# A change to a kernel

A Trainium2 kernel in raw Bass. Each change is traced through the code before it is run; then its result is given, and at the end why.

## The inputs

From the reference program:

~~~python
kernel_name = 'mk_vit_tower_cls_d2_tok_img256_r4_68784e'
~~~

The reference program's inputs, by name, type and shape:

~~~text
x: float32 [128, 1, 96, 96]
cls_tok: float32 [1, 1, 64]
L0_tok_W: float32 [7, 64]
L0_tok_b: float32 [64]
L0_attn_base_phases: float32 [2048, 64]
L0_attn_Wk1: float32 [64, 64]
L0_attn_bk1: float32 [64]
L0_attn_Wk2: float32 [64, 32]
L0_attn_bk2: float32 [32]
L0_attn_Wq1: float32 [64, 64]
L0_attn_bq1: float32 [64]
L0_attn_Wq2: float32 [64, 32]
L0_attn_bq2: float32 [32]
L0_attn_Wvc: float32 [64, 64]
L0_attn_bvc: float32 [64]
L0_attn_Wvp: float32 [64, 64]
L0_attn_bvp: float32 [64]
L0_attn_Wg1: float32 [64, 16]
L0_attn_bg1: float32 [16]
L0_attn_Wg2: float32 [16, 2]
L0_attn_bg2: float32 [2]
L0_attn_ln_g: float32 [64]
L0_attn_ln_b: float32 [64]
L0_attn_Wo: float32 [64, 64]
L0_attn_bo: float32 [64]
L0_ffn_Wg: float32 [8, 64]
L0_ffn_bg: float32 [8]
L0_ffn_W1: float32 [8, 256, 64]
L0_ffn_b1: float32 [8, 256]
L0_ffn_W2: float32 [8, 64, 256]
L0_ffn_b2: float32 [8, 64]
L1_attn_nu_log: float32 [64]
L1_attn_theta_log: float32 [64]
L1_attn_gamma_log: float32 [64]
L1_attn_B_re: float32 [64, 64]
L1_attn_B_im: float32 [64, 64]
L1_attn_C_re: float32 [64, 64]
L1_attn_C_im: float32 [64, 64]
L1_ffn_ln1_w: float32 [64]
L1_ffn_ln2_w: float32 [64]
L1_ffn_wq: float32 [64, 64]
L1_ffn_wk: float32 [32, 64]
L1_ffn_wv: float32 [32, 64]
L1_ffn_wo: float32 [64, 64]
L1_ffn_router_w: float32 [8, 64]
L1_ffn_w1: float32 [8, 170, 64]
L1_ffn_w2: float32 [8, 64, 170]
L1_ffn_w3: float32 [8, 170, 64]
~~~

## The kernel

This version passes the check below. Parts that the changes do not touch are left out, as marked.

~~~python
import numpy as np
import concourse.bass as bass
from concourse import mybir
from contextlib import ExitStack
F32 = mybir.dt.float32
F32R = mybir.dt.float32r
ALU = mybir.AluOpType
ACT = mybir.ActivationFunctionType
AX = mybir.AxisListType
B = 128
D = 64
L = 65
T = 5
NT = L // T
TOK = T * B
HALF = TOK // 2
E = 8
# ... lines 18 to 20 left out
GRID = 8
# ... lines 22 to 48 left out
        self.eng, self.sem, self.total, self.k, self.i, self.per = eng, sem, 0, 0, 0, 0
    def enter(self, i, per):
        self.i, self.per, self.k = i, per, 0
    def leave(self, steps):
        assert self.k == self.per, (self.k, self.per)
        self.total, self.i, self.k, self.per = self.total + steps * self.per, 0, 0, 0
# ... lines 55 to 67 left out
def norm_statistics(dve, chain, src, cen, sq, stats, rstd_asked, eps=EPS_LN):
# ... lines 69 to 74 left out
    dve.tensor_scalar(var, var, 1.0 / D, eps, ALU.mult, ALU.add).then_inc(rstd_asked, 1)
NORM_LINKS = 5
def over_width(per_token):
    return per_token.unsqueeze(2).to_broadcast([B, T, D])
def rstd_step(pool, stats, minus_half, rstd_asked, rstd_ready, n):
    pool.wait_ge(rstd_asked, n)
    pool.tensor_tensor(stats[:, 2, :], stats[:, 1, :], minus_half[:, 0:T], ALU.pow).then_inc(rstd_ready, 1)
# ... lines 82 to 97 left out
def columns(widths):
    out, at = {}, 0
# ... lines 100 to 103 left out
def tokenizer(nc, x, dram_early, dram_middle, dram_late, early, middle, late, h, minus_half, nT, late_in):
# ... lines 105 to 109 left out
    with ExitStack() as ctx:
# ... lines 111 to 129 left out
        with nc.Block() as block:
# ... lines 131 to 182 left out
            def _(act):
# ... lines 184 to 188 left out
                for half in range(2):
                    act.wait_ge(cols_mm, half + 1)
                    act.copy(Z[:, half * 512:(half + 1) * 512], psZ[:, half * 512:(half + 1) * 512]).then_inc(cols_out, 1)
# ... lines 192 to 220 left out
def project0(nc, early, c, h, n_all, minus_half, nT, phi, gate_diff):
    NG = 16
    with ExitStack() as ctx:
        room = Room(nc, ctx, "project0")
        sb, ps = room.sb, room.ps
        cen, stats = [sb(f"cen{k}", [B, T, D]) for k in range(3)], [sb(f"stats{k}", [B, 3, T]) for k in range(3)]
# ... lines 227 to 237 left out
        def at(t, g):
            return t[:, g * TOK:(g + 1) * TOK]
        with nc.Block() as block:
# ... lines 241 to 246 left out
            def _(dve):
                chain = Chain(dve, step)
                def centre(g):
# ... lines 250 to 253 left out
                    dve.tensor_tensor(cen[g % 3][:, :, :], tile, over_width(mean), ALU.subtract).then_inc(cen_set, 1)
                def variance(g):
# ... lines 256 to 258 left out
                    dve.tensor_scalar(var, var, 1.0 / D, EPS_LN, ALU.mult, ALU.add).then_inc(rstd_asked, 1)
                def normalise(g):
                    dve.wait_ge(rstd, g + 1)
                    dve.tensor_tensor(n_all[:, g * T:(g + 1) * T, :], cen[g % 3][:, :, :], over_width(stats[g % 3][:, 2, :]),
                                      ALU.mult).then_inc(n_set, 1)
# ... lines 264 to 301 left out
            def _(act):
                def square(g):
                    act.wait_ge(cen_set, g + 1)
                    need(act, rstd_asked, g)
                    act.activation(sq[:, :, :], cen[g % 3][:, :, :], ACT.Square).then_inc(sq_set, 1)
                def keep_norm(g):
                    act.wait_ge(T_mm, g + 1)
                    act.copy(at(nT, g)[0:D, :], psT[:, 0:TOK]).then_inc(nT_set, 1)
# ... lines 310 to 334 left out
            def _(pe):
                def transposes(g):
                    pe.wait_ge(n_set, g + 1)
                    need(pe, nT_set, g)
                    for t in range(T):
                        last = pe.transpose(psT[:, t * B:(t + 1) * B], n_all[:, g * T + t, :], early[:, c["ident"]])
                    last.then_inc(T_mm, 1)
# ... lines 342 to 354 left out
                def second_layer(g):
# ... lines 356 to 358 left out
                    for half in range(2):
                        for x in range(2):
                            rows = slice(D * x, D * x + D)
                            last = pe.matmul(psB[D * half:D * half + D, x, :], early[rows, c["wkq2"]][:, rows],
                                             hidden[rows, :, HALF_B * half:HALF_B * half + HALF_B], start=True, stop=True)
# ... lines 364 to 383 left out
def content0(nc, early, c, h, n_all, nT, phi, gate_diff, gates, cs, cs_diag):
    HB = BG // 2
    with ExitStack() as ctx:
# ... lines 387 to 396 left out
        (c_blank, c_step, c_feat, c_nTb, c_V, c_val, c_S, c_score, c_O, c_out, c_ang, c_cs, c_tanh, c_tab, moved_set, added) = room.sems(
            "blank step feat nTb V val S score O out ang cs tanh tab moved added")
        def group(x, i):
            return phi[:, x, :].rearrange("p (t b) -> p t b", b=HALF_B)[:, :, i * HB:(i + 1) * HB]
        with nc.Block() as block:
            @block.gpsimd
            def _(pool):
# ... lines 404 to 406 left out
                for g in range(NT):
                    need(pool, added, g)
                    tokens = slice(g * T, (g + 1) * T)
                    pool.tensor_tensor(n_all[:, tokens, :], n_all[:, tokens, :],
                                       early[:, c["bo0"]].unsqueeze(1).to_broadcast([B, T, D]), ALU.add).then_inc(moved_set, 1)
# ... lines 412 to 415 left out
            def _(act):
# ... lines 417 to 422 left out
                def values(i):
                    act.wait_ge(c_V, i + 1)
                    need(act, c_O, i)
                    act.copy(val[0:L, :, :], psV[:, :, :]).then_inc(c_val, 1)
# ... lines 427 to 437 left out
            def _(pe):
# ... lines 439 to 444 left out
                def scores(i):
                    pe.wait_ge(c_feat, i * 2 + 2)
                    need(pe, c_score, i * 2)
                    for j in range(HB):
                        for half in range(2):
                            rows = slice(D * half, D * half + D)
                            last = pe.matmul(psS[:, half, j * L:(j + 1) * L], kf[i % 2][rows, j, :], qf[i % 2][rows, j, :],
# ... lines 452 to 472 left out
            def _(dve):
# ... lines 474 to 481 left out
                def turn_back(k):
# ... lines 483 to 485 left out
                    tokens = slice(k * T, (k + 1) * T)
                    dve.tensor_tensor(cs_diag[:, tokens, :], early[:, c["stack2"]].unsqueeze(1).to_broadcast([128, T, D]),
                                      cs_norm[:, tokens].unsqueeze(2).to_broadcast([128, T, D]), ALU.mult).then_inc(c_tab, 1)
# ... lines 489 to 492 left out
                def weigh_scores(i):
                    dve.wait_ge(c_S, i + 1)
                    need(dve, c_O, i)
                    for k in range(2):
                        dve.tensor_tensor(score[0:L, k * HB:(k + 1) * HB, :],
                                          psS[:, k, 0:HB * L].rearrange("s (b t) -> s b t", t=L),
                                          early[0:L, c["causal0"]].unsqueeze(1).to_broadcast([L, HB, L]),
# ... lines 500 to 517 left out
def combine0(nc, early, c, h, nT, phi, gates, cs, cs_diag, late_in):
    W = 8
    TILES = [(0, 1)] + [(1 + W * k, W) for k in range((L - 1) // W)]
    N = len(TILES)
    with ExitStack() as ctx:
# ... lines 523 to 527 left out
        cen, stats = [sb(f"cen{k}", [B, W, D]) for k in range(2)], [sb(f"stats{k}", [B, 3, W]) for k in range(2)]
# ... lines 529 to 534 left out
        (step, half_set, P_mm, z_set, Q_mm, C_mm, con_set, pos_set, mix_set, cen_set, sq_set, rstd_asked, rstd, normed_set,
         N_mm, NT_set, W_mm, added) = room.sems(
            "step half_set P_mm z_set Q_mm C_mm con_set pos_set mix_set cen_set sq_set rstd_asked rstd normed_set "
            "N_mm NT_set W_mm added")
        ident = early[:, c["ident"]]
        def over(x, n):
            return x[:, 0:n].unsqueeze(2).to_broadcast([B, n, D])
        with nc.Block() as block:
            @block.gpsimd
            def _(pool):
                pool.memset(halves[:, :], -0.5).then_inc(half_set, 1)
                pool.wait_ge(half_set, 1)
                for g, (t0, n) in enumerate(TILES):
                    pool.wait_ge(rstd_asked, g + 1)
                    pool.tensor_tensor(stats[g % 2][:, 2, 0:n], stats[g % 2][:, 1, 0:n], halves[:, 0:n], ALU.pow).then_inc(rstd, 1)
                pool.wait_ge(late_in, 32)
            @block.vector
            def _(dve):
                chain = Chain(dve, step)
                def sums(g):
                    t0, n = TILES[g]
# ... lines 556 to 558 left out
                    for k in range(n):
                        values, turn = psP[:, k * B:(k + 1) * B], cs[:, t0 + k:t0 + k + 1]
# ... lines 561 to 570 left out
                def mixing(g):
                    t0, n = TILES[g]
                    mean = stats[g % 2][:, 0, :]
# ... lines 574 to 580 left out
                def variance(g):
                    n = TILES[g][1]
                    var = stats[g % 2][:, 1, 0:n]
                    dve.wait_ge(sq_set, g + 1)
                    chain.link(dve.tensor_reduce(var, sq[:, 0:n, :], axis=AX.X, op=ALU.add))
                    dve.tensor_scalar(var, var, 1.0 / D, EPS_LN, ALU.mult, ALU.add).then_inc(rstd_asked, 1)
                def normalise(g):
                    n = TILES[g][1]
                    dve.wait_ge(rstd, g + 1)
                    need(dve, N_mm, g - 1)
                    dve.tensor_tensor(normed[g % 2][:, 0:n, :], cen[g % 2][:, 0:n, :], over(stats[g % 2][:, 2, :], n),
                                      ALU.mult).then_inc(normed_set, 1)
                def residual(g):
                    t0, n = TILES[g]
                    dve.wait_ge(W_mm, g + 1)
                    dve.tensor_tensor(h[:, t0:t0 + n, :], h[:, t0:t0 + n, :], psW[0][:, 0:n, :], ALU.add).then_inc(added, 1)
# ... lines 597 to 609 left out
            def _(act):
                def gated(g, psum, side, into, done):
                    t0, n = TILES[g]
                    for k in range(n):
                        ins = act.activation(into[g % 2][:, k, :], psum[:, k, :], ACT.Copy,
                                             scale=gates[:, side, t0 + k:t0 + k + 1])
# ... lines 616 to 624 left out
                def turned(g):
# ... lines 626 to 628 left out
                    rows, pairs = (slice(0, D), 1) if n == 1 else (slice(0, 128), n // 2)
                    act.activation(normedT[g % 2][rows, 0:pairs, :].rearrange("p k b -> p (k b)"), psN[rows, 0:pairs * B],
                                   ACT.Identity, bias=early[rows, c["lnb"]], scale=early[rows, c["lng"]]).then_inc(NT_set, 1)
                def square(g):
                    n = TILES[g][1]
                    act.wait_ge(cen_set, g + 1)
                    need(act, rstd_asked, g)
# ... lines 636 to 648 left out
            def _(pe):
                def position_values(g):
                    t0, n = TILES[g]
                    need(pe, z_set, g)
                    for begin in range(0, n * B, 512):
                        m = min(512, n * B - begin)
                        last = pe.matmul(psP[:, begin:begin + m], early[:, c["wvp"]],
                                         nT[:, t0 * B + begin:t0 * B + begin + m], start=True, stop=True)
                    last.then_inc(P_mm, 1)
                def contents(g):
                    t0, n = TILES[g]
                    need(pe, con_set, g)
                    for k in range(n):
                        for half in range(2):
                            rows = slice(D * half, D * half + D)
                            last = pe.matmul(psC[0][rows, k, :], phi[rows, 0, (t0 + k) * HALF_B:(t0 + k + 1) * HALF_B],
                                             ident[rows, rows], start=True, stop=True)
                    last.then_inc(C_mm, 1)
                def positions(g):
                    t0, n = TILES[g]
                    pe.wait_ge(z_set, g + 1)
                    need(pe, pos_set, g - 1)
                    for k in range(n):
                        last = pe.matmul(psQ[g % 2][:, k, :], z[g % 2][:, k, :], cs_diag[:, t0 + k, :], start=True, stop=True)
                    last.then_inc(Q_mm, 1)
                def turn(g):
# ... lines 675 to 677 left out
                    if n == 1:
                        last = pe.transpose(psN[0:D, 0:B], normed[g % 2][:, 0, :], ident)
                    else:
                        for k in range(n // 2):
                            last = pe.transpose(psN[:, k * B:(k + 1) * B],
                                                normed[g % 2][:, 2 * k:2 * k + 2, :].rearrange("b t d -> b (t d)"), ident)
# ... lines 684 to 711 left out
def top_two(dve, chain, val, room, descend, big):
    eq, ranked, left, best, first, second, m1, m2 = room
    for at, (values, place, top) in enumerate(((val, first, m1), (left, second, m2))):
        over = lambda x: x.unsqueeze(2).to_broadcast([B, T, E])
        yield from chain.spread(dve.tensor_reduce(top, values, axis=AX.X, op=ALU.max))
        yield from chain.spread(dve.tensor_tensor(eq, values, over(top), ALU.is_equal))
        yield from chain.spread(dve.tensor_tensor(ranked, eq, descend, ALU.mult))
        yield from chain.spread(dve.tensor_reduce(best, ranked, axis=AX.X, op=ALU.max))
        yield from chain.spread(dve.tensor_tensor(place, ranked, over(best), ALU.is_equal))
        if at == 0:
# ... lines 722 to 735 left out
def moe(nc, layer, late, early, src, resid, out, minus_half):
# ... lines 737 to 739 left out
    PAIRS = E // 2
# ... lines 741 to 746 left out
    col_of, piece_ends, at = {}, [], 0
    for p in range(PAIRS):
        for kind in range(KINDS):
            for chunk in chunks[p]:
                col_of[kind, chunk] = at
                at += SPLIT
        piece_ends.append(at)
    assert at == NUP
# ... lines 755 to 775 left out
    with ExitStack() as ctx:
# ... lines 777 to 779 left out
        nrm = sb("nrm_twice", [B, T, 2, D])
        cen, sq, stats = sb("cen", [B, T, D]), sb("sq", [B, T, D]), sb("stats", [B, 3, T])
# ... lines 782 to 784 left out
        scaled = sb("scaled", [B, T, E * D])
        sum4, sum2, sum1 = sb("sum4", [B, T, 4 * D]), sb("sum2", [B, T, 2 * D]), sb("sum1", [B, T, D])
        weights = sb("weights", [B, L, E])
        small = {k: sb("r_" + k, [B, T, E]) for k in "val eq ranked left first second d prob".split()}
        tiny = {k: sb("r_" + k, [B, T]) for k in "m0 m1 m2 best diff ex den rec w2 sum".split()}
        psU = [ps(f"psU{k}", 128, HALF) for k in range(4 if layer == 0 else 5)]
        psY = ps("psY", 128, 1024)[:, :].rearrange("p (x n) -> p x n", x=2)[:, :, 0:HALF]
        MBANKS = 2 - layer
        psM = ps("psM", 128, MBANKS * 512)
        LOGITS_AT = TOK if layer == 0 else 128
        logits_ps = psM[:, LOGITS_AT:LOGITS_AT + T * E].rearrange("b (t e) -> b t e", e=E)
        (step, rstd_asked, rstd, n_set, twice_set, T_mm, nTr_set, L_mm,
         L_read, exp_asked, exp_set, routed, up_mm, gate_mm, hid_act, hid_dve, down_mm, y_out, out_mm, scaled_set,
         summed, added, stored, pool_step, act_taken, silu_table) = room.sems(
            "step rstd_asked rstd n_set twice_set T_mm nTr_set L_mm "
# ... lines 800 to 805 stand in the diff
                need(eng, hid_dve, g * DVE_PER + (dve_upto[u] - (DVE_PER if u < 0 else 0)))
            else:
                need(eng, hid_act, g * ACT_PER + (act_upto[u] - (ACT_PER if u < 0 else 0)))
        def wait_ring(eng, g, u):
            need(eng, down_mm, g * PAIRS + (units[u][0] - 1))
        if layer == 0:
            LOGITS, DOWN = (0, 2), 4
            OUTS = [(0, 7), (1, 2), (1, 7), (2, 2), (2, 6)]
            TURN = [(3, 2)]
            WEIGH = [(0, 7), (1, 3), (1, 7), (2, 3), (2, 7)]
            TWICE, KEEP, EXP = (1, 5), [(3, 2)], (3, 0)
            NORM_STEPS, ASK_STEPS, END_STEPS = 5, TOP_TWO_LINKS, 5
            SLOTS = {(0, 4): "aannnnnn", (1, 4): "naaaaaa", (2, 4): "aaaaaaa", (3, 4): "eeeeee"}
        else:
            LOGITS, DOWN = (0, 0), 1
            OUTS = [(0, 3), (1, 0), (1, 3), (2, 0), (2, 2)]
            TURN = [(3, 1), (3, 3)]
            WEIGH = OUTS
            TWICE, KEEP, EXP = (1, 3), [(3, 1), (3, 3)], (0, 3)
            NORM_STEPS, ASK_STEPS, END_STEPS = 2, 1, 18
            SLOTS = {(0, 1): "aaaannn", (1, 1): "neeeeee", (2, 1): "eeeeee", (3, 1): "eeeeeee"}
        def places():
            return [(p, k, first_of[p] + k) for p in range(PAIRS) for k in range(2 * len(chunks[p]))]
        with nc.Block() as block:
            @block.gpsimd
            def _(pool):
                chain = Chain(pool, pool_step)
                def deviation(g):
                    rstd_step(pool, stats, minus_half, rstd_asked, rstd, g + 1)
# ... lines 835 to 854 left out
                    chain.leave(1)
            @block.sync
            def _(sp):
                if layer == 1:
                    with sp.Fori(0, NT) as g:
                        sp.wait_ge(added, g + 1)
                        sp.dma_start(out[:, bass.ds(g * T, T), :], resid[:, bass.ds(g * T, T), :]).then_inc(stored, 16)
                    sp.wait_ge(stored, 16 * NT)
            @block.scalar
            def _(act):
                def second_copy(g):
                    act.wait_ge(n_set, g + 1)
                    act.copy(nrm[:, :, 1, :], nrm[:, :, 0, :]).then_inc(twice_set, 1)
                def keep_transposed(g, slot, part):
                    t0, t1 = TURNS[part]
                    act.wait_ge(T_mm, g * len(TURNS) + (part + 1))
                    take_waits(act, act_taken)
                    into, turned = nTr[slot][:, t0 * B:t1 * B], psM[:, 0:(t1 - t0) * B]
                    if layer == 0:
                        act.copy(into, turned).then_inc(nTr_set, 1)
                    else:
                        act.activation(into, turned, ACT.Copy, scale=late[:, c["ln2"]]).then_inc(nTr_set, 1)
                def exponentials(g):
# ... lines 878 to 882 left out
                def read_y(g, slot, p):
# ... lines 884 to 886 left out
                    dst = y[slot][:, p, :].rearrange("d (x n) -> d x n", x=2)
                    if layer == 0:
                        ins = act.activation(dst, psY, ACT.Identity, bias=late[:, c["b2"]][:, p:p + 1])
                    else:
                        ins = act.copy(dst, psY)
# ... lines 892 to 905 left out
                def body(g, slot, before, front):
                    for p, k, u in places():
                        evict(g, u)
                        if layer == 1 and front and (p, k) == KEEP[0]:
                            keep_transposed(g + 1, 1 - slot, 0)
                        if k == DOWN:
                            if p > 0:
                                read_y(g, slot, p - 1)
                            elif before:
                                read_y(g - 1, 1 - slot, PAIRS - 1)
                        if layer == 0 and front and (p, k) == KEEP[0]:
                            keep_transposed(g + 1, 1 - slot, 0)
                        if layer == 1 and front and (p, k) == KEEP[1]:
                            keep_transposed(g + 1, 1 - slot, 1)
                        if front and (p, k) == TWICE:
                            second_copy(g + 1)
                        if (p, k) == EXP:
                            exponentials(g)
                if layer == 1:
                    act.activation(sil[0][:, 0:1], late[:, c["ln2"]], ACT.Silu).then_inc(silu_table, 1)
                    act.wait_ge(silu_table, 1)
                second_copy(0)
                for part in range(len(TURNS)):
                    keep_transposed(0, 0, part)
                over_bodies(act, body)
                body(NT - 1, 0, True, False)
                read_y(NT - 1, 0, PAIRS - 1)
            @block.vector
            def _(dve):
                chain = Chain(dve, step)
                def norm(g):
                    tile = src[:, bass.ds(g * T, T), :]
                    mean, var = stats[:, 0, :], stats[:, 1, :]
                    if layer == 0:
                        yield from chain.spread(dve.tensor_reduce(mean, tile, axis=AX.X, op=ALU.add))
                        yield from chain.spread(dve.tensor_scalar(mean, mean, 1.0 / D, None, ALU.mult))
                        yield from chain.spread(dve.tensor_tensor(cen[:, :, :], tile, over_width(mean), ALU.subtract))
                        tile = cen[:, :, :]
                    yield from chain.spread(dve.tensor_tensor(sq[:, :, :], tile, tile, ALU.mult))
                    yield from chain.spread(dve.tensor_reduce(var, sq[:, :, :], axis=AX.X, op=ALU.add))
                    dve.tensor_scalar(var, var, 1.0 / D, EPS_LN if layer == 0 else EPS_RMS, ALU.mult, ALU.add).then_inc(rstd_asked, 1)
                    yield
                    dve.wait_ge(rstd, g + 1)
                    need(dve, T_mm, g * len(TURNS))
                    dve.tensor_tensor(nrm[:, :, 0, :], tile, over_width(stats[:, 2, :]), ALU.mult).then_inc(n_set, 1)
                    yield
                descend = early[:, ec["descend"]].rearrange("b (t e) -> b t e", e=E)
                S = {k: v[:, :, :] for k, v in small.items()}
                V = {k: v[:, :] for k, v in tiny.items()}
                def over(x):
                    return x.unsqueeze(2).to_broadcast([B, T, E])
                def ask_routing(g):
                    dve.wait_ge(L_mm, g + 1)
                    if layer == 0:
                        dve.tensor_tensor(S["val"], logits_ps, late[:, c["gbias0"]].unsqueeze(1).to_broadcast([B, T, E]),
# ... lines 961 to 1006 left out
                def weigh(g, t):
# ... lines 1008 to 1011 left out
                    dve.tensor_tensor(scaled[:, t, :].rearrange("b (e d) -> b e d", e=E),
                                      psM[:, bank:bank + E * D].rearrange("b (e d) -> b e d", e=E),
                                      weights[:, bass.ds(g * T + t, 1), :].squeeze(1).unsqueeze(2).to_broadcast([B, E, D]),
# ... lines 1015 to 1028 left out
                def body(g, slot, before, front):
                    work = {"a": ask_routing(g), "e": end_routing(g)}
                    if front:
# ... lines 1032 to 1049 left out
                over_bodies(dve, body, chain, NORM_STEPS + ASK_STEPS + END_STEPS)
                chain.enter(0, ASK_STEPS + END_STEPS)
                body(NT - 1, 0, True, False)
                chain.leave(1)
                for t in range(T):
                    weigh(NT - 1, t)
            @block.tensor
            def _(pe):
                def transposes(g, part):
                    t0, t1 = TURNS[part]
                    pe.wait_ge(twice_set, g + 1)
                    need(pe, L_read, g)
                    if part == 0:
                        need(pe, scaled_set, (g - 1) * T)
# ... lines 1064 to 1071 stand in the diff
                    need(pe, scaled_set, (g - 1) * T)
                    for t in range(T):
                        at = LOGITS_AT + t * E
                        last = pe.matmul(psM[:, at:at + E], nTr[slot][0:D, t * B:(t + 1) * B], late[0:D, gate_cols],
                                         start=True, stop=True)
                    last.then_inc(L_mm, 1)
                def up(g, slot, u):
                    p, half, chunk = units[u]
                    if u == 0 or layer == 1 and half == 1 and units[u - 1][1] == 0:
                        pe.wait_ge(nTr_set, g * len(TURNS) + (half + 1 if layer == 1 else 1))
# ... lines 1082 to 1091 left out
                    for x, (psum, col, done) in enumerate(turns):
                        rows, at = slice(D * x, D * x + D), up_cols.start + col
                        pe.matmul(psum[:, 0:HALF], late[rows, at:at + SPLIT], nTr[slot][rows, half * HALF:(half + 1) * HALF],
# ... lines 1095 to 1102 left out
                    for half, side, u, block_at, start, stop in downs(p):
                        last = pe.matmul(psY[64 * side:64 * side + 64, half, :], w[:, block_at, :], hid[hid_of[u]][:, :],
                                         start=start, stop=stop)
                    last.then_inc(down_mm, 1)
                def token_major(g, slot, t):
                    if t == 0:
                        pe.wait_ge(y_out, (g + 1) * PAIRS)
# ... lines 1110 to 1116 stand in the diff
                        if layer == 1 or k % 2 == 0:
                            up(g, slot, u)
                        if (p, k) == LOGITS:
                            logits(g, slot)
                        if layer == 1 and front and (p, k) == TURN[0]:
                            transposes(g + 1, 0)
                        if k == DOWN:
# ... lines 1124 to 1127 left out
                        if before:
                            for t in range(T):
                                if OUTS[t] == (p, k):
                                    if t == 0:
                                        pe.wait_ge(L_read, g + 1)
                                    token_major(g - 1, 1 - slot, t)
                        if layer == 0 and front and (p, k) == TURN[0]:
                            transposes(g + 1, 0)
                        if layer == 1 and front and (p, k) == TURN[1]:
# ... lines 1137 to 1144 left out
def recurrence(nc, late, early, h, minus_half):
    c, ec = columns(LATE)[0], columns(EARLY)[0]
    W = 2 * D
    with ExitStack() as ctx:
# ... lines 1149 to 1154 left out
        into, through, last_through = sb("into", [128, 3 * W]), sb("through", [128, T * D]), sb("last_through", [128, D])
        n_tile, nT = [sb(f"n_tile{k}", [B, T, D]) for k in range(2)], [sb(f"nT{k}", [128, 3, B]) for k in range(2)]
        cen, stats = [sb(f"cen{k}", [B, T, D]) for k in range(3)], [sb(f"stats{k}", [B, 3, T]) for k in range(3)]
# ... lines 1158 to 1161 left out
        (step, exps, ang_set, trig_set, tg_set, part_set, lam_set, in_set, out_mm, out_set, into_mm, into_set, through_mm,
         through_set, zeros, cen_set, sq_set, rstd_asked, rstd, n_set, T_mm, nT_set, S_mm, s_set, Y_mm, added) = room.sems(
            "step exps ang_set trig_set tg_set part_set lam_set in_set out_mm out_set into_mm into_set through_mm "
            "through_set zeros cen_set sq_set rstd_asked rstd n_set T_mm nT_set S_mm s_set Y_mm added")
        ident = early[:, ec["ident"]]
        powers = early[:, ec["descend"]][:, E - T:E]
        with nc.Block() as block:
            @block.gpsimd
            def _(pool):
# ... lines 1171 to 1175 left out
                for g in range(NT):
                    rstd_step(pool, stats[g % 3], minus_half, rstd_asked, rstd, g + 1)
            @block.scalar
            def _(act):
                def square(g):
                    act.wait_ge(cen_set, g + 1)
                    need(act, rstd_asked, g)
                    act.activation(sq[:, :, :], cen[g % 3][:, :, :], ACT.Square).then_inc(sq_set, 1)
                def keep_transposed(g):
                    act.wait_ge(T_mm, g + 1)
                    need(act, Y_mm, g - 1)
                    need(act, S_mm, g - 1)
                    act.copy(nT[g % 2][:, :, :].rearrange("p k b -> p (k b)"), psT[g % 2][:, 0:3 * B]).then_inc(nT_set, 1)
                def keep_state(g):
                    act.wait_ge(S_mm, g + 1)
                    need(act, Y_mm, g)
                    act.copy(s[g % 2][:, :], psS[g % 2][:, 0:B]).then_inc(s_set, 1)
# ... lines 1193 to 1214 left out
                act.copy(into[:, 0:2 * W], psI[:, 0:2 * W]).then_inc(into_set, 1)
                act.copy(into[D:, 2 * W:], psI[D:, 2 * W:3 * W]).then_inc(into_set, 1)
# ... lines 1217 to 1223 left out
            def _(pe):
                def transposes(g):
                    pe.wait_ge(n_set, g + 1)
                    need(pe, nT_set, g - 1)
                    for k, t in enumerate((0, 2, 3)):
                        last = pe.transpose(psT[g % 2][:, k * B:(k + 1) * B],
                                            n_tile[g % 2][:, t:t + 2, :].rearrange("b t d -> b (t d)"), ident)
                    last.then_inc(T_mm, 1)
                def tables():
                    pe.wait_ge(in_set, 1)
                    pe.wait_ge(lam_set, T)
                    for j in range(T):
                        at = (T - 1 - j) * D
                        last = pe.matmul(psO[:, at:at + D], lam[:, j, :], late[:, c["cT"]], start=True, stop=True)
                    last.then_inc(out_mm, 1)
                    for k, rows, at in ((4, 0, 0), (3, D, 0), (2, 0, W), (1, D, W), (0, D, 2 * W)):
                        last = pe.matmul(psI[rows:rows + D, at:at + W], in_w[:, :], lam[:, T - k, :] if k else ident,
# ... lines 1241 to 1243 left out
                    for rows in (0, D):
                        last = pe.matmul(psO[rows:rows + D, 0:T * D], in_w[:, :], out_w[:, 0:T * D], start=True, stop=True)
# ... lines 1246 to 1280 left out
            def _(dve):
                chain = Chain(dve, step)
                def centre(g):
                    mean = stats[g % 3][:, 0, :]
# ... lines 1285 to 1287 left out
                    dve.tensor_tensor(cen[g % 3][:, :, :], tile, over_width(mean), ALU.subtract).then_inc(cen_set, 1)
                def variance(g):
                    var = stats[g % 3][:, 1, :]
                    dve.wait_ge(sq_set, g + 1)
                    chain.link(dve.tensor_reduce(var, sq[:, :, :], axis=AX.X, op=ALU.add))
                    dve.tensor_scalar(var, var, 1.0 / D, EPS_LN, ALU.mult, ALU.add).then_inc(rstd_asked, 1)
                def normalise(g):
                    dve.wait_ge(rstd, g + 1)
                    need(dve, T_mm, g - 1)
                    dve.tensor_tensor(n_tile[g % 2][:, :, :], cen[g % 3][:, :, :], over_width(stats[g % 3][:, 2, :]),
                                      ALU.mult).then_inc(n_set, 1)
# ... lines 1299 to 1313 left out
                dve.tensor_tensor(trig[:, :, :], trig[:, :, :], mod[:, :].unsqueeze(1).to_broadcast([128, 2, T]),
# ... lines 1315 to 1317 left out
                for j in range(T):
                    dve.wait_ge(part_set, j + 1)
                    dve.scalar_tensor_tensor(lam[:, j, :], ident, trig[:, 1, j:j + 1], part[j % 2][:, :],
# ... lines 1321 to 1347 left out
def project1(nc, late, early, h, x, minus_half, nT, qx, kx, sides):
    c, ec = columns(LATE)[0], columns(EARLY)[0]
    with ExitStack() as ctx:
        room = Room(nc, ctx, "project1")
        sb, ps = room.sb, room.ps
        cen, stats = [sb(f"cen{k}", [B, T, D]) for k in range(3)], [sb(f"stats{k}", [B, 5, T]) for k in range(3)]
# ... lines 1354 to 1356 left out
        (step, half_set, cen_set, sq_set, factors_asked, factors, x_set, n_set, T_mm, nT_set, Q_mm, q_set, K_mm, k_parts_set,
         F_mm, k_set, V_mm, side_set, blank) = room.sems(
            "step half_set cen_set sq_set factors_asked factors x_set n_set T_mm nT_set Q_mm q_set K_mm k_parts_set "
            "F_mm k_set V_mm side_set blank")
        side_ps = psT[:, TOK:TOK + T * B // 4]
        def at(t, g):
            return t[:, g * TOK:(g + 1) * TOK]
        with nc.Block() as block:
            @block.gpsimd
            def _(pool):
                pool.memset(halves[:, :], -0.5).then_inc(half_set, 1)
                pool.wait_ge(half_set, 1)
                for g in range(NT):
# ... lines 1370 to 1372 left out
                    two = stats[g % 3][:, 3:5, :].rearrange("b x t -> b (x t)")
                    pool.tensor_tensor(two, stats[g % 3][:, 1:3, :].rearrange("b x t -> b (x t)"), halves[:, :],
# ... lines 1375 to 1377 left out
            def _(dve):
                chain = Chain(dve, step)
                def centre(g):
                    mean = stats[g % 3][:, 0, :]
# ... lines 1382 to 1384 left out
                    dve.tensor_tensor(cen[g % 3][:, :, :], tile, over_width(mean), ALU.subtract).then_inc(cen_set, 1)
                def variance(g):
                    total, var, both = stats[g % 3][:, 0, :], stats[g % 3][:, 1, :], stats[g % 3][:, 2, :]
# ... lines 1388 to 1391 left out
                def normalise(g):
                    dve.wait_ge(factors, g + 1)
                    need(dve, T_mm, g - 1)
                    dve.tensor_tensor(n_tile[g % 2][:, :, :], cen[g % 3][:, :, :], over_width(stats[g % 3][:, 4, :]),
                                      ALU.mult).then_inc(n_set, 1)
                    dve.tensor_tensor(x[:, g * T:(g + 1) * T, :], cen[g % 3][:, :, :], over_width(stats[g % 3][:, 3, :]),
                                      ALU.mult).then_inc(x_set, 1)
                def rotate(src, table, g, dst):
                    angles = late[:, c[table]][:, g * T:(g + 1) * T].unsqueeze(2).to_broadcast([128, T, B])
# ... lines 1401 to 1406 left out
                def queries(g):
                    dve.wait_ge(Q_mm, g + 1)
                    rotate(psQ, "ropeq", g, at(qx, g)).then_inc(q_set, 1)
# ... lines 1410 to 1427 left out
            def _(act):
# ... lines 1429 to 1432 left out
                def transposed(g):
                    act.wait_ge(T_mm, g + 1)
                    act.activation(at(nT, g)[0:D, :], psT[0:D, 0:TOK], ACT.Copy, scale=late[0:D, c["ln1"]]).then_inc(nT_set, 1)
                def folded(g):
                    act.wait_ge(F_mm, g + 1)
                    act.copy(at(kx, g), psF[:, 0:TOK]).then_inc(k_set, 1)
                def keep_sides(g):
                    act.wait_ge(V_mm, g + 1)
                    if g < NT - 1:
                        act.wait_ge(T_mm, g + 2)
                    act.copy(sides[:, :, g * T:(g + 1) * T].rearrange("p q t -> p t q"),
# ... lines 1444 to 1457 left out
            def _(pe):
                def transposes(g):
                    pe.wait_ge(n_set, g + 1)
                    need(pe, nT_set, g)
                    for t in range(T):
                        last = pe.transpose(psT[0:D, t * B:(t + 1) * B], n_tile[g % 2][:, t, :], early[:, ec["ident"]])
                    last.then_inc(T_mm, 1)
# ... lines 1465 to 1479 left out
                def values_side(g):
                    pe.wait_ge(nT_set, g + 1)
                    need(pe, side_set, g)
                    tokens = at(nT, g).rearrange("p (t q j) -> p t q j", t=T, j=4)
# ... lines 1484 to 1496 left out
def heads1(nc, late, early, nT, qx, kx, sides):
# ... lines 1498 to 1500 left out
    TQ = L - 1
# ... lines 1502 to 1504 left out
    with ExitStack() as ctx:
# ... lines 1506 to 1522 left out
        def over_keys(per_row):
            return per_row.unsqueeze(2).to_broadcast([128, per_row.shape[1], L])
        with nc.Block() as block:
            @block.gpsimd
            def _(pool):
                def keys(i):
                    need(pool, S_mm, (i - 1) * PER)
                    for hd in range(NH):
                        rows = slice(32 * hd, 32 * hd + 32)
                        ins = pool.tensor_copy(kb[i % 2][rows, :, hd, :].rearrange("p b t -> p t b"),
                                               by_token(kx)[rows, :, i * BG:(i + 1) * BG])
# ... lines 1534 to 1541 left out
            def _(pe):
# ... lines 1543 to 1555 left out
                def turn(q):
                    pe.wait_ge(prob_set, q + 1)
                    need(pe, pT_set, q * 2)
                    for pair in range(2):
                        for hd in range(NH):
                            last = pe.transpose(psP[:, pair, hd * 128:(hd + 1) * 128], prob[q % 3][:, pair * NH + hd, :],
                                                early[:, ec["ident"]])
                        last.then_inc(P_mm, 1)
                def values(q):
# ... lines 1565 to 1567 left out
                    for pair in range(2):
                        pe.wait_ge(pT_set, q * 2 + (pair + 1))
                        for j in range(2):
                            b = 2 * pair + j
                            at = b * TQ
                            for hd in range(NH):
                                last = pe.matmul(psO[32 * hd:32 * hd + 32, at:at + TQ],
# ... lines 1575 to 1577 left out
                def values_turned(i):
                    need(pe, val_set, i)
                    for k in range(PER):
                        last = pe.transpose(psV[:, k * 128:(k + 1) * 128], sides[:, i * PER + k, :], early[:, ec["ident"]])
# ... lines 1582 to 1595 left out
            def _(dve):
                dve.tensor_copy(mask[:, :, :], late[:, c["mask1"]].unsqueeze(1).to_broadcast([128, NH, L])).then_inc(consts, 1)
                dve.tensor_copy(unit[:, :], early[:, ec["ident"]][:, 0:TQ]).then_inc(consts, 1)
# ... lines 1599 to 1601 left out
                def less_maximum(q):
# ... lines 1603 to 1608 left out
                    dve.tensor_tensor(prob[q % 3][:, :, :].rearrange("t (b h) s -> t b h s", b=2), view,
                                      top[q % 2][:, :].rearrange("t (b h) -> t b h", b=2).unsqueeze(3).to_broadcast([128, 2, NH, L]),
# ... lines 1611 to 1625 left out
            def _(act):
# ... lines 1627 to 1634 left out
                def keep_turned(q):
                    need(act, O_mm, q - 1)
                    for pair in range(2):
                        act.wait_ge(P_mm, q * 2 + (pair + 1))
                        act.copy(probT[q % 2][0:L, pair, :, :].rearrange("s h t -> s (h t)"), psP[:, pair, :]).then_inc(pT_set, 1)
                def keep_outputs(q):
                    act.wait_ge(O_mm, q + 1)
                    into = nT[:, :].rearrange("p (t b) -> p b t", b=B)[:, q * QUAD:(q + 1) * QUAD, 1:]
                    act.copy(into, psO[:, 0:QUAD * TQ].rearrange("p (b t) -> p b t", t=TQ)).then_inc(y_set, 1)
# ... lines 1644 to 1654 left out
                act.copy(nT[:, 0:B], psO[:, 0:B]).then_inc(first_set, 1)
def output1(nc, late, early, h, x, yT):
    c, ec = columns(LATE)[0], columns(EARLY)[0]
    PAIRS = [(2 * k, 2 if 2 * k + 1 < NT else 1) for k in range((NT + 1) // 2)]
    NPAIR = len(PAIRS)
    with ExitStack() as ctx:
# ... lines 1661 to 1664 left out
        ident = early[:, ec["ident"]]
        with nc.Block() as block:
            @block.tensor
            def _(pe):
                def project(k):
                    g, n = PAIRS[k]
                    need(pe, sides_set, k - 1)
                    for begin, cols in pieces():
                        for s in range(n):
                            at = (g + s) * TOK + begin
# ... lines 1675 to 1677 left out
                def turn(k):
                    rows = D * PAIRS[k][1]
# ... lines 1680 to 1691 left out
            def _(act):
                for k in range(NPAIR):
                    rows = D * PAIRS[k][1]
                    act.wait_ge(A_mm, k + 1)
                    need(act, B_mm, k - 1)
                    act.copy(sides[k % 2][0:rows, :], psA[k % 2][0:rows, 0:TOK]).then_inc(sides_set, 1)
# ... lines 1698 to 1733 left out
def resize_matrix(n):
    scale = n / GRID
    at = (np.arange(GRID) + 0.5) * scale - 0.5
# ... lines 1737 to 1745 left out
def shape_constants():
# ... lines 1747 to 1749 left out
    rows = np.concatenate([m2 @ lo2 @ lo1, m2 @ hi2 @ lo1, m1 @ lo1, m1 @ hi1])
# ... lines 1751 to 1753 left out
    row = np.arange(128)
# ... lines 1755 to 1778 left out
    for name, at in cols.items():
# ... lines 1780 to 1784 left out
    row = lambda v: np.asarray(v).reshape(1, -1)
# ... lines 1786 to 1826 left out
    for name, w, per in (("wqx", f["wq"], 1), ("wkx", f["wk"], 2)):
# ... lines 1828 to 1862 left out
~~~

## The check

Each version is built for the chip and then run in the instruction-level simulator with its race detector on. The run must end, and the outputs must be finite and agree with the reference within bounds. A version can fail by a data race, a semaphore race, a deadlock, NaN or inf, wrong values, a read of memory that it has not written, or a refusal by the build. The simulator fills memory that was never written with NaN and refuses most reads of bytes that still belong to an earlier tile.

## Change 1, to the kernel above

~~~diff
--- before.py
+++ after.py
@@ -800,6 +800,7 @@
             "L_read exp_asked exp_set routed up_mm gate_mm hid_act hid_dve down_mm y_out out_mm scaled_set "
             "summed added stored pool_step act_taken silu_table")
         ident = early[:, ec["ident"]]
+        HALVES = [slice(0, D), slice(D, 2 * D)]
         TURNS = [(0, T)] if layer == 0 else [(0, 4), (4, T)]
         def wait_evicted(eng, g, u):
             if on_dve[u]:
@@ -1064,8 +1065,9 @@
                     else:
                         pe.wait_ge(nTr_set, g * len(TURNS) + part)
                     for t in range(t0, t1):
-                        last = pe.transpose(psM[:, (t - t0) * B:(t - t0 + 1) * B],
-                                            nrm[:, t, :, :].rearrange("b x d -> b (x d)"), ident)
+                        for rows in HALVES:
+                            last = pe.transpose(psM[:, (t - t0) * B + rows.start:(t - t0) * B + rows.stop],
+                                                nrm[rows, t, :, :].rearrange("b x d -> b (x d)"), ident[rows, rows])
                     last.then_inc(T_mm, 1)
                 def logits(g, slot):
                     pe.wait_ge(nTr_set, (g + 1) * len(TURNS))
@@ -1110,7 +1112,9 @@
                     need(pe, scaled_set, g * T + max(t + 1 - MBANKS, 0))
                     for p in range(PAIRS):
                         at = 512 * (t % MBANKS) + p * 128
-                        last = pe.transpose(psM[:, at:at + 128], y[slot][:, p, t * B:(t + 1) * B], ident)
+                        for rows in HALVES:
+                            last = pe.transpose(psM[:, at + rows.start:at + rows.stop],
+                                                y[slot][rows, p, t * B:(t + 1) * B], ident[rows, rows])
                     last.then_inc(out_mm, 1)
                 def body(g, slot, before, front):
                     for p, k, u in places():
~~~

### Trace

1. Hunks in order.
   - Hunk 1, in `moe`: adds the Python list `HALVES = [slice(0, D), slice(D, 2 * D)]`, which is rows 0:64 and 64:128.
   - Hunk 2, in `transposes(g, part)`: each 128x128 transpose of `nrm` into `psM` becomes two transposes, 64 input partitions each, into two 64-column ranges. `T_mm` still increments once.
   - Hunk 3, in `token_major(g, slot, t)`: the same split for `y[slot]` into `psM[:, at:at + 128]`. `out_mm` still increments once.

2. Names and shapes. `HALVES` is set after `ident` and before the closures that use it, and `D` is 64. For rows 0:64, `nrm[rows, t, :, :]` rearranges to [64, 128], `ident[rows, rows]` is [64, 64], and the output `psM[:, 0:64]` is [128, 64] at t=0. For rows 64:128, the input, the identity and the row group all start at partition 64, and the output is columns 64:128. Both operands start on a legal row position. This closes as legal.

3. Values. Is the result still the transpose? With `in.T @ identity`, column i of the output takes input row i. `ident[64:128, 64:128]` is the diagonal block of an identity, hence itself an identity. Rows 64:128 therefore land in columns 64:128, as before, and every column is written once. If the writes land, the numbers match the old ones.

4. Memory and banks. Layer 0: `psM = ps("psM", 128, 2 * 512)`, two 2 KiB banks. In `transposes`, t=0 writes columns 0:64 and 64:128, both in bank 0. t=2 writes 256:320 and 320:384, also bank 0. t=4 writes 512:576 and 576:640, bank 1. Layer 1 has `MBANKS` = 1: t0=0 to t1=4 fills columns 0:512, and part 1 writes columns 0:128, all in the one bank. Each output starts on a multiple of 64 columns, so none crosses a bank.

5. Semaphore counts. `last.then_inc(T_mm, 1)` sits after both loops, so one increment per part remains: in layer 1, two per group, which `act.wait_ge(T_mm, g * len(TURNS) + (part + 1))` expects. `out_mm` still gets one per `token_major` call. The Trainium skill (TensorE page) states that matmuls complete in program order, so an increment on the last covers the earlier ones. No wait is removed, and the deadlock suspicion closes here.

6. Neighbours on the TensorE queue. Can the first and second half of one t run at once in the array? The first uses K rows 0:64, row tile 0; the second uses rows 64:128, row tile 64. The Trainium skill (TensorE page) says that matmuls on distinct row groups run concurrently, starting about 4 ns apart. Their outputs both cover partitions 0:128, so all four quadrants are shared, and the columns lie in the same bank. The skill's PSUM page says different row tiles are not able to access the same PSUM bank at the same time and that software must synchronise them; measured, two such writes into one bank x quadrant raise `PSUM_COLLISION`. Disjoint columns do not help, since the hazard goes by bank and quadrant.

7. Is anything placed between the halves that orders them? The inner loop is
   `for rows in HALVES: last = pe.transpose(...)`
   with no wait or increment between. The waits on `twice_set`, `L_read`, `scaled_set` and `nTr_set` all stand before the t loop. The second half of t and the first half of t+1 also alternate row tiles in the same bank, for example columns 64:128 then 128:192. Program-order start and completion does not remove the overlap in between. This one does not close.

8. How do other row-split matmuls in the kernel place their outputs? `up` sends x=0 and x=1 to a separate `psum` per turn, and `contents` writes `psC[0][rows, k, :]`, so its halves occupy different quadrants. `scores` indexes `psS[:, half, ...]`; its allocation is left out. The visible full-height transposes elsewhere use all 128 partitions, one row tile. The changed code uniquely pairs two row tiles with one visible bank and the same quadrants.

9. `token_major`: t=0, p=0 has at=0, so columns 0:64 from row tile 0 and 64:128 from row tile 64, bank 0. t=1 in layer 0 has at=512, bank 1; t=4 returns to bank 0. For p=3, at=384 gives 384:448 and 448:512. Every pair shares its bank, so this is the same conflict as in step 7.

10. Weighing. Values, shapes, counts and bounds hold. The pair of unordered TensorE writes from row tiles 0 and 64 into one bank across all quadrants occurs on the first `transposes(0, 0)` of layer 0, before `token_major` is reached, and on every schedule, since nothing separates the two instructions. The forecast is that the race detector reports a PSUM bank conflict there. The remaining doubt is whether the check models row-tile overlap for transposes.

Verdict before the run: it fails with a data race (chance of passing: 10 in 100).

### Result

The version failed with a data race.

~~~text
PsumBankConflict: PSUM bank conflict (core 0): PE WRITE(moe0_psM) and the earlier PE WRITE(moe0_psM) both use PSUM bank 6, partitions 0-31, and nothing orders them: the earlier instruction is PE instruction #951 and engine PE is only synchronized with PE instructions through #950. PSUM collision: two Tensor Engine matmuls from different row tiles (stationary operands at SBUF partitions 0 and 64, tiling mode 64x128) write the same PSUM bank quadrant (partitions 0-127 and 0-127) without ordering. The PE array runs different row tiles of one tiling mode concurrently; on trn2 this is NRT error 1004 (PSUM_COLLISION) at 4 or more fp32 columns per matmul and silently wrong sums at 1-2 columns.
Prior Instruction I-5282 :  PE Matmult wait:S[moe0_twice_set]>=1 out=[dt.float32@moe0_psM_set:[[1024, 128], [1, 64]]] in=[dt.float32@early_set+32:[[2246, 64], [1, 64]], dt.float32@moe0_nrm_twice_set:[[640, 64], [1, 128]]] start_tensor_calc=True stop_tensor_calc=True is_transpose=True tile_size=(64, 128) tile_position=(0, 0) 
Current Instruction I-5283 :  PE Matmult out=[dt.float32@moe0_psM_set+64:[[1024, 128], [1, 64]]] in=[dt.float32@early_set+143840:[[2246, 64], [1, 64]], dt.float32@moe0_nrm_twice_set+40960:[[640, 64], [1, 128]]] start_tensor_calc=True stop_tensor_calc=True is_transpose=True tile_size=(64, 128) tile_position=(64, 0) 
~~~

## Trying a fix

Steps 6, 7 and 9 of the trace found this fault. The message's I-5282 (position (0, 0)) and I-5283 (position (64, 0), output +64) are the two halves of t=0 in `transposes(0, 0)`, both in bank 6. This repair orders row tile 64 behind row tile 0, also in `token_major`.

~~~diff
--- before.py
+++ after.py
@@ -796,8 +796,8 @@
         (step, rstd_asked, rstd, n_set, twice_set, T_mm, nTr_set, L_mm,
          L_read, exp_asked, exp_set, routed, up_mm, gate_mm, hid_act, hid_dve, down_mm, y_out, out_mm, scaled_set,
-         summed, added, stored, pool_step, act_taken, silu_table) = room.sems(
+         summed, added, stored, pool_step, act_taken, silu_table, low_turned, low_out) = room.sems(
             "step rstd_asked rstd n_set twice_set T_mm nTr_set L_mm "
             "L_read exp_asked exp_set routed up_mm gate_mm hid_act hid_dve down_mm y_out out_mm scaled_set "
-            "summed added stored pool_step act_taken silu_table")
+            "summed added stored pool_step act_taken silu_table low_turned low_out")
         ident = early[:, ec["ident"]]
         HALVES = [slice(0, D), slice(D, 2 * D)]
@@ -1065,9 +1065,11 @@
                     else:
                         pe.wait_ge(nTr_set, g * len(TURNS) + part)
-                    for t in range(t0, t1):
-                        for rows in HALVES:
+                    for rows, done in zip(HALVES, (low_turned, T_mm)):
+                        if rows.start > 0:
+                            pe.wait_ge(low_turned, g * len(TURNS) + (part + 1))
+                        for t in range(t0, t1):
                             last = pe.transpose(psM[:, (t - t0) * B + rows.start:(t - t0) * B + rows.stop],
                                                 nrm[rows, t, :, :].rearrange("b x d -> b (x d)"), ident[rows, rows])
-                    last.then_inc(T_mm, 1)
+                        last.then_inc(done, 1)
                 def logits(g, slot):
                     pe.wait_ge(nTr_set, (g + 1) * len(TURNS))
@@ -1111,10 +1113,12 @@
                         pe.wait_ge(y_out, (g + 1) * PAIRS)
                     need(pe, scaled_set, g * T + max(t + 1 - MBANKS, 0))
-                    for p in range(PAIRS):
-                        at = 512 * (t % MBANKS) + p * 128
-                        for rows in HALVES:
+                    for rows, done in zip(HALVES, (low_out, out_mm)):
+                        if rows.start > 0:
+                            pe.wait_ge(low_out, g * T + (t + 1))
+                        for p in range(PAIRS):
+                            at = 512 * (t % MBANKS) + p * 128
                             last = pe.transpose(psM[:, at + rows.start:at + rows.stop],
                                                 y[slot][rows, p, t * B:(t + 1) * B], ident[rows, rows])
-                    last.then_inc(out_mm, 1)
+                        last.then_inc(done, 1)
                 def body(g, slot, before, front):
                     for p, k, u in places():
~~~

All transposes of rows 0:64 finish before any of rows 64:128 starts, by a wait on `low_turned` or `low_out`, whose counts grow by one per call. The next writer of each bank already waits through `nTr_set`, `L_read` or `scaled_set`, so no pair stays open. `T_mm` and `out_mm` keep their counts. The risk is two more semaphores, whose allocation is left out; it looks small. Chance of passing: 86 in 100.

The patched version passed the check.

The pass confirms that one wait between the two row passes of a call orders the conflicting writes; the patched version was not run on a chip. The patch cures the fault and keeps the 64-row split. It gives up the overlap of the two row tiles within a call, even across banks: in layer 0, rows 64:128 of t=0 also wait for rows 0:64 of t=4, which lie in the other bank. The hunks in `transposes` and `token_major` were not tested apart. The increments of `L_read` and `scaled_set` stand in left-out lines, so for the order between one call and the next the print alone is not enough, and the claim rests on the pass.

## Why change 1 failed

The deciding rule is the one on the Trainium skill's PSUM page: different row tiles must not write one bank and quadrant at the same time, and ordering them is left to software. Before the change every transpose in `transposes` and `token_major` took all 128 input partitions, so consecutive ones shared one row tile and queue order was enough.

A chip would be harmed: the same page measured error 1004 at 4 or more fp32 columns per matmul, and these transposes write 64.

The trace in hindsight. The forecast was right. Step 6 decided it, by combining distinct row groups with a shared bank and quadrants. Step 7 closed the search for an ordering wait, and step 10 named the first `transposes(0, 0)` of layer 0, which the message confirms.

One sentence of step 7 is too wide: the second half of t and the first half of t+1 do not always share a bank. In layer 0, t=3 ends in columns 448:512 of the first bank of `psM`, and t=4 begins at column 512, in the second, as step 4 itself counts. The two halves of one t always share a bank, so the verdict stands.

Step 8 says that `up` sends its two halves to separate tensors, but the `turns` list that names them is left out. It also does not mention `second_layer`, whose row halves x=0 and x=1 write the same partitions of `psB` at different x; the allocation of `psB` is left out, so the print does not show whether they share a bank.

The result settles the doubt of step 10: the check does model row-tile overlap for transposes. The failing run stopped before the `token_major` pair of step 9. The patched version orders both pairs, and its pass does not show that the second would have been reported.

To carry over. When a TensorE transpose or matmul is split along its input partitions, check that pieces from different row tiles of one tiling mode do not write the same PSUM bank and quadrant without a wait or an explicit drain between; disjoint columns and queue order do not protect them.
